# A change to a kernel

A Trainium2 kernel in raw Bass for eight cores. Each change is traced through the code before it is run; then its result is given, and at the end why.

## The inputs

From the reference program:

~~~python
kernel_name = 'mk_sandwich_d1_jaxref_1024_27425e'
def setup_inputs(seed: int = 0):
    np.random.seed(seed)
    _w = jnp.asarray
    def _L0_attn_setup():
        import jax, jax.numpy as jnp
        import numpy as np
        NUM_HEADS = 16
        WINDOW = 256
        def _sliding_window_attn(x, wq, wk, wv, wo):
            B, S, D = x.shape
            H, W = (NUM_HEADS, WINDOW)
            Dh = D // H
            nb = S // W
            def proj(w):
                y = (x @ w.T).reshape(B, nb, W, H, Dh)
                return y.transpose(0, 3, 1, 2, 4)
            q = proj(wq)
            k = proj(wk)
            v = proj(wv)
            zpad = jnp.zeros((B, H, 1, W, Dh), dtype=x.dtype)
            kpad = jnp.concatenate([zpad, k], axis=2)
            vpad = jnp.concatenate([zpad, v], axis=2)
            k2 = jnp.concatenate([kpad[:, :, :-1], kpad[:, :, 1:]], axis=3)
            v2 = jnp.concatenate([vpad[:, :, :-1], vpad[:, :, 1:]], axis=3)
            scores = jnp.einsum('bhjqd,bhjkd->bhjqk', q, k2) / jnp.sqrt(jnp.asarray(Dh, dtype=x.dtype))
            qi = jnp.arange(W)[:, None]
            ki = jnp.arange(2 * W)[None, :]
            band = (ki >= qi + 1) & (ki <= qi + W)
            kpos_ok = (jnp.arange(nb)[:, None, None] - 1) * W + ki[None] >= 0
            mask = band[None] & kpos_ok
            neg = jnp.finfo(scores.dtype).min
            scores = jnp.where(mask[None, None], scores, neg)
            attn = jax.nn.softmax(scores, axis=-1)
            out = jnp.einsum('bhjqk,bhjkd->bhjqd', attn, v2)
            out = out.transpose(0, 2, 3, 1, 4).reshape(B, S, D)
            return out @ wo.T
        key = jax.random.key(seed)
        k1, k2, k3, k4, k5 = jax.random.split(key, 5)
        B, S, D = (2, 4096, 1024)
        scale = 0.02
        return {'x': jax.random.normal(k1, (B, S, D), dtype=jnp.float32), 'wq': jax.random.normal(k2, (D, D), dtype=jnp.float32) * scale, 'wk': jax.random.normal(k3, (D, D), dtype=jnp.float32) * scale, 'wv': jax.random.normal(k4, (D, D), dtype=jnp.float32) * scale, 'wo': jax.random.normal(k5, (D, D), dtype=jnp.float32) * scale}
    _L0_attn_in = _L0_attn_setup()
    def _L0_ffn_setup():
        import jax, jax.numpy as jnp
        import numpy as np
        INPUT_SIZE = 1024
        OUTPUT_SIZE = 1024
        key = jax.random.key(seed)
        kx, kt, kp, ktn, kpn = jax.random.split(key, 5)
        x = jax.random.normal(kx, (8, 2048, INPUT_SIZE), dtype=jnp.float32)
        theta = jax.random.normal(kt, (INPUT_SIZE, OUTPUT_SIZE), dtype=jnp.float32) * 0.02
        phi = jax.random.normal(kp, (INPUT_SIZE, OUTPUT_SIZE), dtype=jnp.float32) * 0.02
        theta_noise = jax.random.normal(ktn, (INPUT_SIZE, OUTPUT_SIZE), dtype=jnp.float32) * 0.01
        phi_noise = jax.random.normal(kpn, (INPUT_SIZE, OUTPUT_SIZE), dtype=jnp.float32) * 0.01
        return {'x': x, 'theta': theta, 'phi': phi, 'theta_noise': theta_noise, 'phi_noise': phi_noise}
    _L0_ffn_in = _L0_ffn_setup()
    _d = {
        "L0_attn_x": _L0_attn_in["x"],
        "L0_attn_wq": _L0_attn_in["wq"],
        "L0_attn_wk": _L0_attn_in["wk"],
        "L0_attn_wv": _L0_attn_in["wv"],
        "L0_attn_wo": _L0_attn_in["wo"],
        "L0_ffn_theta": _L0_ffn_in["theta"],
        "L0_ffn_phi": _L0_ffn_in["phi"],
        "L0_ffn_theta_noise": _L0_ffn_in["theta_noise"],
        "L0_ffn_phi_noise": _L0_ffn_in["phi_noise"],
    }
    _x0 = _d["L0_attn_x"]
    _d["L0_attn_x"] = jax.random.normal(jax.random.fold_in(jax.random.key(seed), 1), (16, 2048, 1024), dtype=_x0.dtype)
    del _x0
    return _d
~~~

## The kernel

This version passes the check below. Parts that the changes do not touch are left out, as marked.

~~~python
import contextlib
import numpy as np
import concourse.bass as bass
import concourse.mybir as mybir
from concourse.bass_utils import run_bass_kernel_spmd
F32 = mybir.dt.float32
BF16 = mybir.dt.bfloat16
AF = mybir.ActivationFunctionType
ALU = mybir.AluOpType
AX = mybir.AxisListType
D = 1024
DH = 64
W = 256
KC = 8
HP = 8
NBLK = 8
SEQS = 2
NB = SEQS * NBLK
# ... lines 19 to 22 left out
LN_X, LN_O, LN_M = 24, 64, (104, 144)
K_, Q_, V_, O_ = range(4)
T1, T3, T2, T4 = range(4)
class Signal:
# ... lines 27 to 29 left out
    def tick(self, *key):
        self.value += 1
        self.counts[self.name, key] = self.value
        return self.sem, 1
    def land(self, *key):
        self.value += 16
        self.counts[self.name, key] = self.value
        return self.sem, 16
    def at(self, *key):
        return self, self.counts.get((self.name, key), 1) if self.draft else self.counts[self.name, key]
# ... lines 40 to 44 left out
    def wait_ge(self, *events):
        for signal, value in events:
            if value > self.past.get(signal.name, 0):
                self.past[signal.name] = value
                self.e.wait_ge(signal.sem, value)
def tiles(g, qs):
    return range(2 - qs, 3) if g % NBLK == 0 else range(3)
def work_order():
    out = []
    turn = {"d": 0, "s": 0, "banks": DB, "staged": True}
    later = []
# ... lines 56 to 60 left out
    def emit(stage, *a):
        if stage == "kq":
            g, m, which, half = a
            if half == 0:
                held["kq"] = dense_bank()
            out.append((stage, *a, held["kq"]))
        elif stage == "v":
            if a[2] == 0:
                held["v"] = (dense_bank(), dense_bank())
            out.append((stage, *a, held["v"]))
        elif stage == "o":
            g, tt, nh, third = a
            if third == 0:
# ... lines 74 to 80 stand in the diff
                held["f"] = dense_bank()
            out.append((stage, *a, held["f"]))
            if third == 2 and r == 1:
                root(b, tt, nh, nh == 1)
        elif stage == "scores":
            banks = [SB[(turn["s"] + e2) % 4] for e2 in range(2)]
            turn["s"] += 2
            out.append((stage, *a, banks))
        elif stage in ("p1", "p2", "p7"):
            out.append((stage, *a, dense_bank()))
            if stage == "p2" and a[1] == 1:
                root(a[0], 0, 0, False)
        else:
            out.append((stage, *a))
            if stage == "p5" and a[1] == 1:
                root(a[0], 1, 1, False)
            elif stage == "p4" and a[1] == 1:
                root(a[0], 1, 0, True)
            elif stage == "p3" and a[1] == 1:
                root(a[0], 0, 1, True)
# ... lines 101 to 111 left out
        for _ in range(min(n, len(steps))):
# ... lines 113 to 186 left out
    for g in range(NB):
        last = g == NB - 1
        for s in range(HP):
# ... lines 190 to 208 left out
            def nxt(stage, *a):
                if s < 7:
                    emit(stage, g, s + 1, *a)
                elif not last:
                    emit(stage, g + 1, 0, *a)
            def go(n):
                if later:
                    part(later.pop(0))
                run(dense, n)
            per = {4: [1, 1, 1, 1, 0], 5: [1, 1, 1, 1, 1], 6: [1, 1, 1, 1, 2],
                   7: [1, 2, 1, 1, 2]}.get(len(dense), [2, 2, 2, 2, 2])
            if len(dense) == 4 and s in (2, 3, 4, 5, 6):
                per = [1, 1, 1, 0, 1]
            nxt("scores", 0)
# ... lines 223 to 242 stand in the diff
                chunks = range((g - 1) * 16 // (NB - 2), min(g * 16 // (NB - 2), 16))
                for i in chunks:
                    later += trig_chunk(i)
                done = 5 if len(chunks) < 2 else 6
            if s == done:
                drain(later)
                emit("r_load", g)
            if s == (2 if last else done):
                later += x_norm(g + 2)
            if s == 7 and g == NB - 2:
# ... lines 253 to 255 left out
            if s == 6 and last:
                drain(later)
# ... lines 258 to 266 left out
    rows = rows_parts(2)
# ... lines 268 to 285 left out
    for b in range(2, NB):
        emit("res_load", b)
        rows = rows_parts(b + 1) if b + 1 < NB else []
# ... lines 289 to 294 left out
    drain(later)
    return out
def build(counts, draft):
    T = NB * W
    nc = bass.Bass("TRN2", target_bir_lowering=False, dynamic_dma_scratch_size=1024)
    x_d = nc.dram_tensor("x", [T, D], F32, kind="ExternalInput").ap()
    y_d = nc.dram_tensor("y", [T, D], F32, kind="ExternalOutput").ap()
    w_d = [nc.dram_tensor(n, [D, D], F32, kind="ExternalInput").ap() for n in ["wkT", "wqT", "wvT", "woT"]]
    tr_d = [[nc.dram_tensor(n, [D, D], F32, kind="ExternalInput").ap() for n in p]
# ... lines 304 to 307 left out
    x2_d = nc.dram_tensor("x2", [T, D], F32).ap()
    trig_d = nc.dram_tensor("trig", [2, 2, 128, KC * D], BF16).ap()
    sums_d = nc.dram_tensor("sums", [2, 2, 128, 8192], BF16).ap()
    with contextlib.ExitStack() as ctx:
        E = ctx.enter_context
        wreg = [E(nc.sbuf_tensor(f"wreg{i}", [128, 16384], BF16)) for i in range(4)]
        x_sb = E(nc.sbuf_tensor("x_sb", [128, 2048], F32))
        xth = E(nc.sbuf_tensor("xth", [128, 2048], BF16))
        xtl = E(nc.sbuf_tensor("xtl", [128, 2048], BF16))
# ... lines 317 to 327 stand in the diff
        cst = E(nc.sbuf_tensor("cst_s", [128, 8], F32))
        stats = E(nc.sbuf_tensor("stats", [128, 180], F32))
        bank = [E(nc.psum_tensor(f"pb{i}", [128, 512], F32)) for i in range(8)]
        def signal(name):
            return Signal(E(nc.semaphore(name)), name, counts, draft)
# ... lines 333 to 335 left out
        d_x, d_xt, d_trig, d_res, d_p = (signals(n, 2) for n in ["d_x", "d_xt", "d_trig", "d_res", "d_p"])
        d_y, d_sums = signals("d_y", 2), signals("d_sums", 2)
        d_wa, d_wb, d_turn = signals("d_wa", 6), signals("d_wb", 4), signals("d_turn", 4)
        pe_xt, pe_kq, pe_v, pe_o, pe_score, pe_av, pe_f, pe_prod = (
            signal(n) for n in ["pe_xt", "pe_kq", "pe_v", "pe_o", "pe_score", "pe_av", "pe_f", "pe_prod"])
        ve_own, ve_var, ve_xn, ve_xlo, ve_xtl, ve_wlo, ve_v, ve_top, ve_rec, ve_plo, ve_kq = (
            signal(n) for n in ["ve_own", "ve_var", "ve_xn", "ve_xlo", "ve_xtl", "ve_wlo", "ve_v", "ve_top", "ve_rec",
                                "ve_plo", "ve_kq"])
        ve_aolo, ve_on, ve_tsum, ve_quart, ve_tlo, ve_msum, ve_mn, ve_y, ve_sum, ve_low, ve_tot = (
            signal(n) for n in ["ve_aolo", "ve_on", "ve_tsum", "ve_quart", "ve_tlo", "ve_msum", "ve_mn", "ve_y",
                                "ve_sum", "ve_low", "ve_tot"])
        ac_xhi, ac_xth, ac_whi, ac_kq, ac_v, ac_exp, ac_mask, ac_aohi, ac_o, ac_sin, ac_thi, ac_sq, ac_root, ac_high, ac_keep = (
            signal(n) for n in ["ac_xhi", "ac_xth", "ac_whi", "ac_kq", "ac_v", "ac_exp", "ac_mask", "ac_aohi", "ac_o", "ac_sin",
                                "ac_thi", "ac_sq", "ac_root", "ac_high", "ac_keep"])
        po_rstd, po_prob, po_res, po_y, po_mn = (
            signal(n) for n in ["po_rstd", "po_prob", "po_res", "po_y", "po_mn"])
        order = work_order()
        def wh(r, kc, c0, n):
            return wreg[r][:, kc * 1024 + c0:kc * 1024 + c0 + n]
        def wl(r, kc, c0, n):
            return wreg[r][:, 8192 + kc * 1024 + c0:8192 + kc * 1024 + c0 + n]
# ... lines 357 to 371 stand in the diff
            return (kbf[:, h * 4096 + m * 512 + c0:h * 4096 + m * 512 + c0 + n] for h in range(2))
        def v_cols(g, tt, c0, n):
            return (vbf[:, (g % 2) * 4096 + h * 2048 + tt * 1024 + c0:
                        (g % 2) * 4096 + h * 2048 + tt * 1024 + c0 + n] for h in range(2))
        xts = [(xth[:], xtl[:]), (qbf[:, 0:2048], qbf[:, 2048:4096])]
# ... lines 377 to 379 left out
        def staged(which, c):
            if which == O_:
                return (r_sb[:], v_sb[:, 2048:4096])[c % 2], d_wa[4 + c % 2]
# ... lines 383 to 385 left out
            h = kc % 2
            return staged(O_, kc // 2)[0][:, h * 1024:(h + 1) * 1024]
        res = [f32w[:, 0:2048], f32w[:, 2048:4096]]
        sq, mg = f32w[:, 4096:6144], f32w[:, 6144:8192]
# ... lines 390 to 396 stand in the diff
        ta, tb = r_sb[:, 0:1024], r_sb[:, 1024:2048]
        quarter = [x_sb[:, i * 512:(i + 1) * 512] for i in range(4)]
        srow = [r_sb[:, i * 512:(i + 1) * 512] for i in range(4)]
        slo = r_sb[:].bitcast(BF16)
        def tail(b):
            return b == NB - 1
# ... lines 403 to 406 left out
        def ao_bank(s):
            return bank[AB][:] if s == 1 else bank[AB][:, (s % 2) * 256:(s % 2) * 256 + 256]
        def sync_program(e):
            sp = Issuer(e)
            def x_load(n):
                if n == 1:
                    sp.wait_ge(pe_xt.at(0))
                elif 1 < n < NB + 2:
                    sp.wait_ge(d_xt[0].now())
                elif n == NB + 2:
                    sp.wait_ge(d_xt[1].now())
                if n >= NB:
                    sp.wait_ge(d_x2.now())
                src, blk = (x_d, n) if n < NB else (x2_d, n - NB)
                for tt in range(2):
                    r0 = blk * W + tt * 128
                    e.dma_start(out=halves[tt], in_=src[r0:r0 + 128, :]).then_inc(*d_x[tt].land(n))
            def consts():
                e.dma_start(out=cst[:], in_=cst_d).then_inc(*d_const.land("cst"))
                e.dma_start(out=eye, in_=eye_d).then_inc(*d_const.land("eye"))
                e.dma_start(out=mask32, in_=mask_d).then_inc(*d_const.land("all"))
# ... lines 428 to 430 left out
            def w_load(which, c):
                stage, d_w = staged(which, c)
                if which == V_:
                    if c == 0:
                        sp.wait_ge(ac_whi.at(K_, "tile", 1), ve_wlo.at(K_, "tile", 1))
                    else:
                        sp.wait_ge(ac_whi.at(K_, c), ve_wlo.at(K_, c))
                if which == O_ and c >= 2:
                    k = 2 * (c - 2) + 1
                    sp.wait_ge(ac_whi.at(O_, "tile", k), ve_wlo.at(O_, "tile", k))
                src = w_d[which][c * 256:(c + 1) * 256, :].rearrange("(a p) d -> p a d", p=128)
                e.dma_start(out=stage.rearrange("p (a d) -> p a d", d=D), in_=src).then_inc(*d_w.land(which, c))
            def xt_rows(n):
                par = 1 if n == NB + 1 else 0
                if par:
                    sp.wait_ge(pe_score.at(NB - 1, 7, 1))
                else:
                    sp.wait_ge(ve_v.at(n - 1, 1, 1))
                sp.wait_ge(*(ac_xhi.at(n, i) for i in range(2)), *(ve_xlo.at(n, i) for i in range(2)))
                for tt in range(2):
                    for dst, src in zip(xts[par], (xnh[:, tt * 1024:(tt + 1) * 1024],
# ... lines 452 to 480 stand in the diff
                    *d_x2.land(g, tt))
            def r_free():
                sp.wait_ge(d_x2.now(), ve_wlo.at(O_, "tile", 7))
            chunk = {"last": None}
            def t_load(i):
                which, kc, c0 = i // 8, i % 8 // 2, i % 2 * 256
                r_free()
                if i > 0:
                    sp.wait_ge(ve_tlo.at(i - 1, 1))
                for n, dst in enumerate((ta, tb)):
                    for j in range(2):
                        r0 = (kc + 4 * j) * 128
                        src = tr_d[which][n][r0:r0 + 128, :].rearrange("p (j c) -> p j c", j=2)[:, :, c0:c0 + 256]
                        e.dma_start(out=dst[:, j * 512:(j + 1) * 512].rearrange("p (j c) -> p j c", j=2),
                                    in_=src).then_inc(*d_tin.land(i))
                chunk["last"] = i
            def t_store(i):
                which, kc, c0 = i // 8, i % 8 // 2, i % 2 * 256
                sp.wait_ge(ac_thi.at(i, 0), ve_tlo.at(i, 0))
                for n in range(2):
                    for j in range(2):
                        o = (kc + 4 * j) * D
                        dst = trig_d[which, n, :, o:o + D].rearrange("p (j c) -> p j c", j=2)[:, :, c0:c0 + 256]
                        src = obf[:, n * 1024 + j * 512:n * 1024 + (j + 1) * 512].rearrange("p (j c) -> p j c", j=2)
                        e.dma_start(out=dst, in_=src).then_inc(*d_tout.land(i, 0))
            def s_store(i):
                which, kc, c0 = i // 8, i % 8 // 2, i % 2 * 256
                sp.wait_ge(ac_thi.at(i, 1), ve_tlo.at(i, 1))
                for n in range(2):
                    dst = sums_d[which, n].rearrange("p (q k) -> p q k", q=4)[
                        :, :, kc * 512 + c0:kc * 512 + c0 + 256]
                    src = obf[:, n * 1024:(n + 1) * 1024].rearrange("p (q c) -> p q c", q=4)
                    e.dma_start(out=dst, in_=src).then_inc(*d_tout.land(i, 1))
            def r_load(g):
# ... lines 515 to 526 left out
            def sums_load(r):
                if r == 1:
                    sp.wait_ge(pe_av.at(NB - 1, 7))
                else:
                    sp.wait_ge(pe_o.at(NB - 1, 1, 1))
                for n in range(2):
                    e.dma_start(out=sums[r][n], in_=sums_d[r, n]).then_inc(*d_sums[r].land())
            def res_load(b):
                if b == 0:
                    sp.wait_ge(ve_v.at(NB - 1, 1, 1))
                if b > 1:
                    sp.wait_ge(d_y[b % 2].now())
# ... lines 539 to 542 left out
            def m_app(b, tt):
                r0 = b * W + tt * 128
                for h, done in ((0, ve_y), (1, po_y)):
                    sp.wait_ge(done.at(b, tt))
# ... lines 547 to 549 left out
            def r_turn_a(b):
                dah, dal = qrt[b % 2][0]
                if b < 4:
                    sp.wait_ge(pe_o.at(NB - 1, 1, 1))
                else:
                    sp.wait_ge(pe_prod.at(b - 2, "p3", 0), pe_prod.at(b - 2, "p3", 1))
                sp.wait_ge(ac_high.at(b, "a"), ve_low.at(b, "a"), ac_high.at(b, "a2"), ve_low.at(b, "a2"))
                for n, (c, w) in enumerate(((0, 1024), (1024, 512))):
                    for dst, src in ((dah, xnh), (dal, xlo)):
                        e.dma_start_transpose(out=dst[:, c:c + w].rearrange("p (k t) -> p k t", t=128),
                                              in_=src[:, c:c + w]).then_inc(*d_turn[n].land(b))
            def r_turn_s(b, q):
# ... lines 562 to 568 stand in the diff
                if b + 1 < NB:
                    sp.wait_ge(d_turn[0].now(), d_turn[1].now())
                    for tt in range(2):
                        r0 = (b + 1) * W + tt * 128
                        e.dma_start(out=halves[tt], in_=x2_d[r0:r0 + 128, :]).then_inc(*d_x[tt].land(NB + b + 1))
            def last_row(b):
                r0 = b * W
                for h in (1, 0):
                    sp.wait_ge(ve_y.at(b, "last", h))
# ... lines 578 to 585 stand in the diff
                if stage in stages:
                    stages[stage](*a)
            sp.wait_ge(d_y[0].now(), d_y[1].now())
        def tensor_program(e):
            pe = Issuer(e)
# ... lines 591 to 598 left out
            def wait_xt(n, f):
                if n < 1:
                    pe.wait_ge(ac_xth.at(n, f), ve_xtl.at(n, f))
                else:
                    pe.wait_ge(d_xt[1 if n == NB + 1 else 0].at(n))
# ... lines 604 to 681 left out
            def scores(g, hp, qs, banks):
                j0 = g % NBLK == 0
                c0 = tiles(g, qs)[0] * 128
# ... lines 685 to 694 left out
                for a, z, buf, tk in pieces:
                    terms = three(*q_cols(hp, qs * 128, 128), *k_cols(hp, buf * 256 + tk, z - a))
                    for n, (q, k) in enumerate(terms):
                        for e2 in range(2):
                            rows = slice(64 * e2, 64 * e2 + 64)
# ... lines 700 to 703 left out
            def attend(g, hp):
                b, h0 = AB, (hp % 2) * 256
                pe.wait_ge(d_p[0].at(g, hp), d_p[1].at(g, hp))
                pe.wait_ge(ve_v.at(g, hp // 4, 1))
                take(b)
                plan = [(g, 0, (0, 2), (1, 1)), (g, 1, (1, 2))]
                if g % NBLK > 0:
                    plan = [(g - 1, 1, (0, 1), (1, 0)), plan[0], (g - 1, 0, (0, 0)), plan[1]]
                for n, (gv, tt, *places) in enumerate(plan):
                    for i in range(3):
                        for e2 in range(2):
                            vh, vl = v_cols(gv, tt, (2 * hp + e2) * DH, DH)
                            lv, low = ((vh, 0), (vh, 1), (vl, 0))[i]
                            (qs, p) = places[0]
                            t0 = pt_tile(low, e2, qs, p)
                            if len(places) == 2:
                                rp = pt[:, t0:t0 + 12:11, :]
                                out = bank[b][64 * e2:64 * e2 + 64, h0:h0 + 256].rearrange("p (a b) -> p a b", b=128)
                            else:
                                rp = pt[:, t0, :]
                                out = bank[b][64 * e2:64 * e2 + 64, h0 + qs * 128:h0 + qs * 128 + 128]
                            t = e.matmul(out, lv, rp, start=(n == 0 and i == 0), stop=(n == len(plan) - 1 and i == 2))
                t.then_inc(*pe_av.tick(g, hp))
                if hp > 0:
                    read_out[b] = ve_aolo.at(g, hp)
# ... lines 729 to 800 left out
        def vector_program(e):
            ve = Issuer(e)
            def own(t, *more):
                t.then_inc(*ve_own.tick())
                ve.wait_ge(ve_own.now())
            def bn(src, base, i):
                for h in range(2):
                    o = base + i * 12 + h * 6
                    t = e.bn_stats(stats[:, o:o + 6], src[:, h * 512:(h + 1) * 512])
                return t
# ... lines 811 to 818 left out
            def normed(dst, src, base, i):
                return e.tensor_scalar(dst, src, stats[:, base + 24 + 2 * i:base + 25 + 2 * i],
                                       stats[:, base + 30 + i:base + 31 + i], op0=ALU.subtract, op1=ALU.mult)
            def low(dst, src, hi):
                return e.scalar_tensor_tensor(dst, src, 1.0, hi, op0=ALU.mult, op1=ALU.subtract)
# ... lines 824 to 876 left out
            def x_app(n, i):
                ve.wait_ge(po_rstd.at("x", n))
                normed(halves[i], halves[i], LN_X, i).then_inc(*ve_xn.tick(n, i))
            def x_low(n, i):
                ve.wait_ge(ac_xhi.at(n, i))
                low(xlo[:, i * 2048:i * 2048 + 1024], halves[i], xnh[:, i * 1024:(i + 1) * 1024]).then_inc(
                    *ve_xlo.tick(n, i))
            def v(g, nh, k2, banks):
                if k2 < 3:
                    return
                for tt in range(2):
                    hi, lo = v_cols(g, tt, nh * 512, 512)
                    ve.wait_ge(ac_v.at(g, nh, tt))
                    low(lo, bank[banks[tt]][:], hi).then_inc(*ve_v.tick(g, nh, tt))
            def scores(g, hp, qs, banks):
                c0 = tiles(g, qs)[0] * 128
                col = (hp % 2) * 12 + qs * 6
                ve.wait_ge(pe_score.at(g, hp, qs))
                ve.wait_ge(ac_mask.at())
                for e2 in range(2):
                    sc = bank[banks[e2]][:, c0:384]
                    if c0 == 0:
                        edge = bank[banks[e2]][:, 0:512].rearrange("p (a b) -> p a b", b=256)[:, :, 0:128]
                        medge = mask[:].rearrange("p (a b) -> p a b", b=128)
                    else:
                        edge, medge = bank[banks[e2]][:, 256:384], mask[:, 128:256]
                    own(e.tensor_tensor(edge, edge, medge, ALU.add))
                    e.tensor_reduce(stats[:, col + e2:col + e2 + 1], sc, axis=AX.X, op=ALU.max,
                                    negate=True).then_inc(*ve_top.tick(g, hp, qs, e2))
            def recip(g, hp, qs):
                col = (hp % 2) * 12 + qs * 6
                ve.wait_ge(ac_exp.at(g, hp, qs, 1))
# ... lines 909 to 919 stand in the diff
                ve.wait_ge(ac_aohi.at(g, s))
                if g > 0:
                    ve.wait_ge(pe_o.at(g - 1, 1, 1))
# ... lines 923 to 933 stand in the diff
                    t = e.scalar_tensor_tensor(ta, ta, HALF_PI_REST, tb, op0=ALU.add, op1=ALU.add)
                else:
                    t = e.tensor_add(ta, ta, tb)
                t.then_inc(*ve_tsum.tick(i))
# ... lines 938 to 952 left out
            def t_low(i, n):
                ve.wait_ge(ac_thi.at(i, n))
                low(obf[:, 1024:2048], (tb, ta)[n], obf[:, 0:1024]).then_inc(*ve_tlo.tick(i, n))
# ... lines 956 to 968 left out
            def m_app(b, tt):
                ve.wait_ge(po_rstd.at("m", b, tt))
                row = tt * 1024
                for h in (1, 0):
# ... lines 973 to 976 left out
                    else:
# ... lines 978 to 980 left out
                        e.tensor_tensor(rh, rh, mh, ALU.add).then_inc(*ve_y.tick(b, tt))
# ... lines 982 to 987 left out
            def s_free(b):
                if b == 2:
                    ve.wait_ge(d_x2.at(NB - 1, 1))
                else:
                    ve.wait_ge(d_turn[2].at(b - 1), d_turn[3].at(b - 1))
            def r_sums(b, q):
                a11, a12, a21, a22 = quarter
                if q == 0:
                    ve.wait_ge(ve_xn.at(NB + b, 1))
# ... lines 997 to 1003 left out
            def r_low_a(b):
                ve.wait_ge(ac_high.at(b, "a"), ve_sum.at(b, 1))
                low(xlo[:, 0:1024], halves[0], xnh[:, 0:1024]).then_inc(*ve_low.tick(b, "a"))
            def r_low_a2(b):
                ve.wait_ge(ac_high.at(b, "a2"), ve_low.at(b, "a"))
                low(xlo[:, 1024:1536], quarter[3], xnh[:, 1024:1536]).then_inc(*ve_low.tick(b, "a2"))
            def r_low_s(b, q):
                c = slice(q * 1024, (q + 1) * 1024)
# ... lines 1012 to 1018 stand in the diff
                    ve.wait_ge(ve_msum.at(b - 1, tt, nh))
                elif nh == 0:
                    ve.wait_ge(ve_y.at(b - 1, tt))
                else:
                    ve.wait_ge(po_y.at(b - 1, tt))
            def total(b, r, name, held, tt, nh, prod):
# ... lines 1025 to 1027 left out
                e.tensor_tensor(part_of(r, tt, nh), bank[in_bank[r, name]][:], hold[n], ALU.add).then_inc(
# ... lines 1029 to 1075 left out
        def scalar_program(e):
            ac = Issuer(e)
            def copy(dst, src, **k):
                return e.activation(dst, src, AF.Copy, **k)
# ... lines 1080 to 1088 left out
            def wk_split(kc):
                ac.wait_ge(d_wa[(0, 5)[kc]].at("tile", kc))
                copy(wreg[K_][:, kc * 1024:(kc + 1) * 1024], f32o[:, kc * 1024:(kc + 1) * 1024]).then_inc(
                    *ac_whi.tick(K_, "tile", kc))
            def w_split(which, c):
                stage, d_w = staged(which, c)
                ac.wait_ge(d_w.at(which, c))
                if which == V_:
                    ac.wait_ge(ve_wlo.at(Q_, 3))
                copy(wreg[which][:, c * 2048:(c + 1) * 2048], stage).then_inc(*ac_whi.tick(which, c))
            def wo_hi(kc):
                ac.wait_ge(staged(O_, kc // 2)[1].at(O_, kc // 2), ve_wlo.at(V_, 3))
                copy(wreg[O_][:, kc * 1024:(kc + 1) * 1024], wo_stage(kc)).then_inc(*ac_whi.tick(O_, "tile", kc))
            def kq_out(which, g, m, b):
                ac.wait_ge(pe_kq.at(which, g, m))
                if g > 0:
                    ac.wait_ge(pe_score.at(g - 1, m, 1))
                hi, _ = k_cols(m, (g % 2) * 256, 256) if which == K_ else q_cols(m, 0, 256)
                copy(hi, bank[b][:, 0:256], scale=(1.0, 0.125)[which]).then_inc(*ac_kq.tick(which, g, m))
# ... lines 1108 to 1113 left out
            def v(g, nh, k2, banks):
                if k2 < 3:
                    return
                for tt in range(2):
                    hi, _ = v_cols(g, tt, nh * 512, 512)
                    ac.wait_ge(pe_v.at(g, nh, 3, tt))
# ... lines 1120 to 1158 stand in the diff
                ac.wait_ge(ve_tsum.at(i))
                if i < 8:
                    t = e.activation(tb, ta, AF.Sin, bias=cst[:, 0:1], scale=1.0)
                else:
                    t = e.activation(tb, ta, AF.Sin)
                t.then_inc(*ac_sin.tick(i))
            def t_high(i, n):
                if n == 0:
                    ac.wait_ge(ac_sin.at(i))
# ... lines 1168 to 1173 stand in the diff
            def s_store(i):
                o_user["at"] = d_tout.at(i, 1)
            def part_free(b, r, tt, nh):
                if b > 0:
                    ac.wait_ge((ve_y, po_y)[nh].at(b - 1, tt) if r else ve_msum.at(b - 1, tt, nh))
            def f(b, tt, nh, r, third, k):
                if third == 2:
                    ac.wait_ge(pe_f.at(b, tt, nh, r))
                    part_free(b, r, tt, nh)
                    e.activation(part_of(r, tt, nh), bank[k][:], AF.Square).then_inc(*ac_sq.tick(b, r, tt, nh))
            def m_root(b, tt, nh):
                m = part_of(1, tt, nh)
                ac.wait_ge(ve_msum.at(b, tt, nh))
                e.activation(m, m, AF.Sqrt).then_inc(*ac_root.tick(b, tt, nh))
            def high(dst, src, b, *key):
                copy(dst, src).then_inc(*ac_high.tick(b, *key))
            def r_high_a(b):
                ac.wait_ge(ve_xn.at(NB + b, 0))
                if b == 2:
                    ac.wait_ge(d_xt[1].at(NB + 1))
                else:
                    ac.wait_ge(d_turn[1].at(b - 1))
                    ac.wait_ge(d_turn[0].at(b - 1))
                high(xnh[:, 0:1024], halves[0], b, "a")
            def r_high_a2(b):
                ac.wait_ge(ve_xn.at(NB + b, 1))
                high(xnh[:, 1024:1536], quarter[3], b, "a2")
            def r_high_s(b, q):
                c = slice(q * 1024, (q + 1) * 1024)
                ac.wait_ge(ve_sum.at(b, q))
                if b == 2:
# ... lines 1205 to 1211 stand in the diff
                ac.wait_ge(pe_prod.at(b, prod, r))
                if n in hold_user:
                    ac.wait_ge(hold_user[n])
                copy(hold[n], bank[in_bank[r, bank_name]][:]).then_inc(*ac_keep.tick(b, name, r))
            def square(b, r, tt, nh):
                part = part_of(r, tt, nh)
                ac.wait_ge(ve_tot.at(b, r, tt, nh))
# ... lines 1219 to 1224 left out
            def p7(b, r, k):
                in_bank[r, "b"] = k
                if tail(b):
                    ac.wait_ge(d_turn[0].at(b), d_turn[1].at(b))
# ... lines 1229 to 1238 left out
            def p3(b, r):
                ac.wait_ge(pe_prod.at(b, "p3", r))
                part_free(b, r, 0, 1)
                e.activation(part_of(r, 0, 1), bank[in_bank[r, "a"]][:], AF.Square).then_inc(*ac_sq.tick(b, r, 0, 1))
            def p3_part(b, q):
                c = slice(q * 256, (q + 1) * 256)
                ac.wait_ge(pe_prod.at(b, "p3_part", q))
                part_free(b, 1, 0, 1)
                e.activation(part_of(1, 0, 1)[:, c], bank[in_bank[1, "a"]][:, c], AF.Square).then_inc(
                    *ac_sq.tick(b, "part", q))
            def p3_norm(b, q):
                m = part_of(1, 0, 1)[:, q * 256:(q + 1) * 256]
                ac.wait_ge(ve_msum.at(b, "part", q))
# ... lines 1252 to 1258 stand in the diff
                      "p3_norm": p3_norm}
            for stage, *a in order:
                if stage in stages:
                    stages[stage](*a)
        def gpsimd_program(e):
            po = Issuer(e)
            def rstd(base, n, *key):
                po.wait_ge(ve_var.at(*key), d_const.at("all"))
                e.tensor_tensor(stats[:, base + 30:base + 30 + n], stats[:, base + 28:base + 28 + n],
                                cst[:, 2:2 + n], ALU.pow).then_inc(*po_rstd.tick(*key))
            def norm_first():
                rstd(LN_X, 1, "x", 0, 0)
                rstd(LN_O, 1, "x", 0, 1)
            def x_rstd(n):
                rstd(LN_X, 2, "x", n)
            def r_rstd(b):
                rstd(LN_X, 2, "x", NB + b)
            def o_stat(g, tt):
                rstd(LN_O, 1, "o", g, tt)
            def m_stat(b, tt, nh, fin):
                if fin:
                    rstd(LN_M[tt], 1, "m", b, tt)
# ... lines 1281 to 1296 stand in the diff
                e.tensor_tensor(res[b % 2][:, c], res[b % 2][:, c], mg[:, c], ALU.add).then_inc(*po_y.tick(b, tt))
            def last_row(b):
                o = LN_M[0]
                rstd(o, 1, "last", b)
                mh = mg[:, 0:512]
                po.wait_ge(po_rstd.at("last", b))
                e.tensor_scalar(mh, mh, stats[:, o + 24:o + 25], stats[:, o + 30:o + 31], op0=ALU.subtract,
                                op1=ALU.mult).then_inc(*po_mn.tick(b))
            stages = {"norm_first": norm_first, "x_rstd": x_rstd, "r_rstd": r_rstd, "o_stat": o_stat,
                      "m_stat": m_stat, "soft": soft, "o_app": o_app, "m_app": m_app, "last_row": last_row}
# ... lines 1307 to 1309 left out
        block = E(nc.Block())
        @block.sync
        def _(e):
            sync_program(e)
        @block.tensor
        def _(e):
            tensor_program(e)
        @block.vector
        def _(e):
            vector_program(e)
        @block.scalar
        def _(e):
            scalar_program(e)
        @block.gpsimd
        def _(e):
# ... lines 1325 to 1375 left out
~~~

## The check

Each version is built for the chip and then run in the instruction-level simulator with its race detector on. The run must end, and the outputs must be finite and agree with the reference within bounds. A version can fail by a data race, a semaphore race, a deadlock, NaN or inf, wrong values, a read of memory that it has not written, or a refusal by the build. The simulator fills memory that was never written with NaN and refuses most reads of bytes that still belong to an earlier tile. The race detector takes semaphore waits and drains, with what follows from them, as order. Queue order serves between TensorE's matmuls and transposes, except in the row-tile case below; on another engine it does not order a compute instruction's write after an earlier compute instruction's read, whatever the distance. It also counts as data races, when nothing orders them, two engines on one PSUM bank and 32-partition quadrant, reads included; two matmuls from different row tiles of one tiling mode into one bank and quadrant; and two Pool instructions in which different Q7 cores both read or both write the same 16 partitions, the cores being counted from each operand's start partition. A wait on an engine's compute instruction covers its earlier compute instructions. Most reads of SBUF or PSUM bytes last written under another tensor's name are refused, padding included.

## Change 1, to the kernel above

~~~diff
--- before.py
+++ after.py
@@ -74,7 +74,7 @@
                 held["o"] = dense_bank()
             out.append((stage, *a, held["o"]))
             if third == 2 and nh == 1:
-                later.extend([("o_stat", g, tt), ("o_app", g, tt)])
+                later.extend([("o_stat", g, tt), ("o_app", g, tt), ("o_store", g, tt)])
         elif stage == "f":
             b, tt, nh, r, third = a
             if third == 0:
@@ -223,20 +223,22 @@
             go(per[0])
             nxt("scores", 1)
             nxt("recip", 0)
+            nxt("soft", 0, 0)
             go(per[1])
-            nxt("soft", 0, 0)
+            nxt("recip", 1)
+            nxt("soft", 0, 1)
+            go(per[2])
             emit("attend", g, s)
-            nxt("recip", 1)
-            go(per[2])
-            nxt("soft", 0, 1)
             nxt("soft", 1, 0)
+            nxt("soft", 1, 1)
             if s == 0:
                 emit("xt_rows", g + 1)
-            if s > 0:
+            go(per[3])
+            if s > 1:
                 emit("attend_out", g, s)
-            go(per[3])
-            nxt("soft", 1, 1)
             go(per[4])
+            if s == 1:
+                emit("attend_out", g, s)
             if s == 0:
                 emit("x_load", g + 2)
             if s == 2 and g > 0:
@@ -317,11 +319,11 @@
         q_sb = E(nc.sbuf_tensor("q_sb", [128, 2048], F32))
         k_sb = E(nc.sbuf_tensor("k_sb", [128, 4096], F32))
         v_sb = E(nc.sbuf_tensor("v_sb", [128, 4096], F32))
-        p_sb = E(nc.sbuf_tensor("p_sb", [128, 1920], F32))
+        p_sb = E(nc.sbuf_tensor("p_sb", [128, 1152], F32))
+        phl = E(nc.sbuf_tensor("phl", [128, 3072], BF16))
         pt_sb = E(nc.sbuf_tensor("pt_sb", [128, 1536], F32))
         aoh = E(nc.sbuf_tensor("aoh", [128, 2048], BF16))
         aol = E(nc.sbuf_tensor("aol", [128, 2048], BF16))
-        o_sb = E(nc.sbuf_tensor("o_sb", [128, 1024], F32))
         r_sb = E(nc.sbuf_tensor("r_sb", [128, 2048], F32))
         xnh = E(nc.sbuf_tensor("xnh", [128, 2048], BF16))
         mask = E(nc.sbuf_tensor("mask_s", [128, 256], BF16))
@@ -357,15 +359,27 @@
         def three(hi_a, lo_a, hi_b, lo_b):
             return [(hi_a, hi_b), (hi_a, lo_b), (lo_a, hi_b)]
         eye, mask32 = pt_sb[:, 0:128], pt_sb[:, 128:384]
-        qbf, obf, kbf, vbf = (t[:].bitcast(BF16) for t in (q_sb, o_sb, k_sb, v_sb))
+        qbf, kbf, vbf = (t[:].bitcast(BF16) for t in (q_sb, k_sb, v_sb))
         pbf, ptbf, wbf = p_sb[:].bitcast(BF16), pt_sb[:].bitcast(BF16), wreg[3][:]
+        obf, xn32 = xnh[:], xnh[:].bitcast(F32)
+        shf = pbf[:, 0:2048]
         pt = ptbf.rearrange("p (t c) -> p t c", c=128)
-        def unit(e2, qs):
-            return qs * 960 + e2 * 576
+        def serial(g, hp, qs, e2):
+            return (g * HP + hp) * 4 + qs * 2 + e2
+        def unit(g, hp, qs, e2):
+            return serial(g, hp, qs, e2) % 3 * 384
+        def unit_before(g, hp, qs, e2):
+            n = serial(g, hp, qs, e2) - 3
+            return n // 32, n // 4 % 8, n // 2 % 2, n % 2
         def split(e2, qs):
-            return qs * 1920 + (768, 384)[e2], qs * 1920 + (0, 1152)[e2]
+            return qs * 1536 + e2 * 384, qs * 1536 + 768 + e2 * 384
         def pt_tile(low, e2, qs, p):
-            return qs * 12 + (6 if low == e2 else 0) + e2 * 3 + p
+            return qs * 12 + low * 6 + e2 * 3 + p
+        def before(g, hp):
+            n = g * HP + hp - 1
+            return n // HP, n % HP
+        def o_buf(g):
+            return xn32 if g < NB - 1 else p_sb[:, 0:1024]
         def q_cols(m, c0, n):
             return (qbf[:, h * 2048 + m * 256 + c0:h * 2048 + m * 256 + c0 + n] for h in range(2))
         def k_cols(m, c0, n):
@@ -390,7 +404,7 @@
         def part_of(r, tt, nh):
             o = tt * 1024 + nh * 512
             return (sq, mg)[r][:, o:o + 512]
-        qrt = [((pbf[:, 0:1536], pbf[:, 1536:3072]), (aoh[:], aol[:])),
+        qrt = [((phl[:, 0:1536], phl[:, 1536:3072]), (aoh[:], aol[:])),
                ((ptbf[:, 0:1536], ptbf[:, 1536:3072]), (xth[:], xtl[:]))]
         sums = [(wbf[:, 0:8192], wbf[:, 8192:16384]), (kbf, vbf)]
         hold = [v[:, i * 512:(i + 1) * 512] for v, n in ((q_sb, 4), (x_sb, 2)) for i in range(n)]
@@ -452,29 +466,26 @@
                                                    xlo[:, tt * 2048:tt * 2048 + 1024])):
                         dst = dst.rearrange("p (k t) -> p k t", t=256)[:, :, tt * 128:(tt + 1) * 128]
                         e.dma_start_transpose(out=dst, in_=src).then_inc(*d_xt[par].land(n))
-            read_pt = {"by": None}
             def soft(g, hp, qs, e2):
                 if e2 == 0:
                     return
                 c0 = tiles(g, qs)[0] * 128
                 sp.wait_ge(po_prob.at(g, hp, qs, 1))
-                if read_pt["by"]:
-                    sp.wait_ge(pe_av.at(*read_pt["by"]))
+                if g + hp > 0:
+                    sp.wait_ge(pe_av.at(*before(g, hp)))
                 for block in range(2):
                     if block:
                         sp.wait_ge(ve_plo.at(g, hp, qs, 1))
-                    src, t0 = qs * 1920 + block * 768, qs * 12 + block * 6
+                    src, t0 = qs * 1536 + block * 768, qs * 12 + block * 6
                     if c0 == 0:
-                        e.dma_start_transpose(out=pt[:, t0:t0 + 6, :], in_=pbf[:, src:src + 768]).then_inc(
+                        e.dma_start_transpose(out=pt[:, t0:t0 + 6, :], in_=phl[:, src:src + 768]).then_inc(
                             *d_p[qs].land(g, hp))
                     else:
                         for j in range(2):
                             e.dma_start_transpose(
                                 out=pt[:, t0 + 3 * j + c0 // 128:t0 + 3 * j + 3, :],
-                                in_=pbf[:, src + j * 384 + c0:src + (j + 1) * 384]).then_inc(*d_p[qs].land(g, hp))
-            def attend(g, hp):
-                read_pt["by"] = (g, hp)
-            def o_app(g, tt):
+                                in_=phl[:, src + j * 384 + c0:src + (j + 1) * 384]).then_inc(*d_p[qs].land(g, hp))
+            def o_store(g, tt):
                 r0 = g * W + tt * 128
                 sp.wait_ge(po_res.at(g, tt))
                 e.dma_start(out=x2_d[r0:r0 + 128, :], in_=r_sb[:, tt * 1024:(tt + 1) * 1024]).then_inc(
@@ -562,7 +573,7 @@
                 dsh, dsl = qrt[b % 2][1]
                 c = slice(q * 1024, (q + 1) * 1024)
                 sp.wait_ge(ac_high.at(b, "s", q), ve_low.at(b, "s", q))
-                for dst, src in ((dsh, obf), (dsl, slo)):
+                for dst, src in ((dsh, shf), (dsl, slo)):
                     e.dma_start_transpose(out=dst[:, c].rearrange("p (k t) -> p k t", t=128),
                                           in_=src[:, c]).then_inc(*d_turn[2 + q].land(b))
             def r_next(b):
@@ -578,8 +589,8 @@
                     e.dma_start(out=y_d[r0:r0 + 128, h * 512:(h + 1) * 512],
                                 in_=res[b % 2][:, h * 512:(h + 1) * 512]).then_inc(*d_y[b % 2].land(b, 0, h))
             stages = {"x_load": x_load, "consts": consts, "wk_tile": wk_tile, "w_load": w_load, "xt_rows": xt_rows,
-                      "soft": soft, "attend": attend,
-                      "o_app": o_app, "t_load": t_load, "t_store": t_store, "s_store": s_store, "r_load": r_load,
+                      "soft": soft,
+                      "o_store": o_store, "t_load": t_load, "t_store": t_store, "s_store": s_store, "r_load": r_load,
                       "trig_load": trig_load, "sums_load": sums_load, "res_load": res_load, "m_app": m_app,
                       "r_turn_a": r_turn_a, "r_turn_s": r_turn_s, "r_next": r_next, "last_row": last_row}
             for stage, *a in order:
@@ -909,11 +920,13 @@
                 e.reciprocal(stats[:, col + 4:col + 6], stats[:, col + 2:col + 4]).then_inc(*ve_rec.tick(g, hp, qs))
             def soft(g, hp, qs, e2):
                 c0 = tiles(g, qs)[0] * 128
-                u, (h, l) = unit(e2, qs), split(e2, qs)
+                u, (h, l) = unit(g, hp, qs, e2), split(e2, qs)
                 col = (hp % 2) * 12 + qs * 6
                 ve.wait_ge(po_prob.at(g, hp, qs, e2))
-                e.scalar_tensor_tensor(pbf[:, l + c0:l + 384], p_sb[:, u + c0:u + 384],
-                                       stats[:, col + 4 + e2:col + 5 + e2], pbf[:, h + c0:h + 384], op0=ALU.mult,
+                if g + hp > 0:
+                    ve.wait_ge(d_p[qs].at(*before(g, hp)))
+                e.scalar_tensor_tensor(phl[:, l + c0:l + 384], p_sb[:, u + c0:u + 384],
+                                       stats[:, col + 4 + e2:col + 5 + e2], phl[:, h + c0:h + 384], op0=ALU.mult,
                                        op1=ALU.subtract).then_inc(*ve_plo.tick(g, hp, qs, e2))
             def attend_out(g, s):
                 c = ao_cols(s)
@@ -923,11 +936,11 @@
                 low(aol[:, c], ao_bank(s), aoh[:, c]).then_inc(*ve_aolo.tick(g, s))
             def o_stat(g, tt):
                 ve.wait_ge(ac_o.at(g, tt, 1))
-                own(bn(o_sb[:], LN_O, 0))
+                own(bn(o_buf(g), LN_O, 0))
                 variance(LN_O, 1, "o", g, tt)
             def o_app(g, tt):
                 ve.wait_ge(po_rstd.at("o", g, tt))
-                normed(o_sb[:], o_sb[:], LN_O, 0).then_inc(*ve_on.tick(g, tt))
+                normed(o_buf(g), o_buf(g), LN_O, 0).then_inc(*ve_on.tick(g, tt))
             def t_sum(i):
                 ve.wait_ge(d_tin.at(i))
                 if i < 8:
@@ -1012,7 +1025,7 @@
                 ve.wait_ge(ac_high.at(b, "s", q), ve_sum.at(b, 1))
                 if q == 1:
                     ve.wait_ge(ve_low.at(b, "s", 0))
-                low(slo[:, c], r_sb[:, c], obf[:, c]).then_inc(*ve_low.tick(b, "s", q))
+                low(slo[:, c], r_sb[:, c], shf[:, c]).then_inc(*ve_low.tick(b, "s", q))
             in_bank = {}
             def part_free(b, r, tt, nh):
                 if r == 0:
@@ -1120,39 +1133,41 @@
                     if g > 0:
                         ac.wait_ge(pe_av.at(g - 1, 4 * nh + 3), ve_wlo.at(O_, "tile", 7))
                     copy(hi, bank[banks[tt]][:]).then_inc(*ac_v.tick(g, nh, tt))
+            o_user = {"at": None, "rows": None}
+            def o_free():
+                if o_user["at"]:
+                    ac.wait_ge(o_user["at"])
+            def xt_rows(n):
+                o_user["rows"] = d_xt[0 if n <= NB else 1].at(n)
             def x_high(n, i):
                 ac.wait_ge(ve_xn.at(n, i))
                 if n > 1:
                     ac.wait_ge(d_xt[0].at(n - 1))
+                o_free()
                 copy(xnh[:, i * 1024:(i + 1) * 1024], halves[i]).then_inc(*ac_xhi.tick(n, i))
-            moved = {}
             def scores(g, hp, qs, banks):
                 c0 = tiles(g, qs)[0] * 128
                 col = (hp % 2) * 12 + qs * 6
                 for e2 in range(2):
-                    u = unit(e2, qs)
+                    u = unit(g, hp, qs, e2)
                     ac.wait_ge(ve_top.at(g, hp, qs, e2))
-                    if qs in moved:
-                        ac.wait_ge(moved[qs])
+                    if serial(g, hp, qs, e2) > 2:
+                        ac.wait_ge(ve_plo.at(*unit_before(g, hp, qs, e2)))
                     e.activation(p_sb[:, u + c0:u + 384], bank[banks[e2]][:, c0:384], AF.Exp,
                                  bias=stats[:, col + e2:col + e2 + 1], scale=1.0,
                                  accum_out=stats[:, col + 2 + e2:col + 3 + e2]).then_inc(*ac_exp.tick(g, hp, qs, e2))
-            def soft(g, hp, qs, e2):
-                moved[qs] = d_p[qs].at(g, hp)
             def attend_out(g, s):
                 ac.wait_ge(pe_av.at(g, s))
                 if g > 0:
                     ac.wait_ge(pe_o.at(g - 1, 1, 1))
                 copy(aoh[:, ao_cols(s)], ao_bank(s)).then_inc(*ac_aohi.tick(g, s))
-            o_user = {"at": None}
-            def o_free():
-                if o_user["at"]:
-                    ac.wait_ge(o_user["at"])
             def o(g, tt, nh, third, b):
                 if third == 2:
                     ac.wait_ge(pe_o.at(g, tt, nh))
                     o_free()
-                    copy(o_sb[:, nh * 512:(nh + 1) * 512], bank[b][:]).then_inc(*ac_o.tick(g, tt, nh))
+                    if g < NB - 1:
+                        ac.wait_ge(o_user["rows"])
+                    copy(o_buf(g)[:, nh * 512:(nh + 1) * 512], bank[b][:]).then_inc(*ac_o.tick(g, tt, nh))
             def o_app(g, tt):
                 o_user["at"] = po_res.at(g, tt)
             def t_sin(i):
@@ -1168,6 +1183,7 @@
                 else:
                     ac.wait_ge(ve_quart.at(i, 2))
                 o_free()
+                ac.wait_ge(o_user["rows"])
                 copy(obf[:, 0:1024], (tb, ta)[n]).then_inc(*ac_thi.tick(i, n))
             def t_store(i):
                 o_user["at"] = d_tout.at(i, 0)
@@ -1205,7 +1221,7 @@
                     ac.wait_ge(d_x2.at(NB - 1, 1))
                 else:
                     ac.wait_ge(d_turn[2].at(b - 1), d_turn[3].at(b - 1))
-                high(obf[:, c], r_sb[:, c], b, "s", q)
+                high(shf[:, c], r_sb[:, c], b, "s", q)
             in_bank, hold_user = {}, {}
             def keep(b, r, bank_name, name, prod):
                 n = hold_of(b, name, r)
@@ -1252,7 +1268,7 @@
                 e.activation(m, m, AF.Sqrt).then_inc(*ac_root.tick(b, "part", q))
             stages = {"consts": consts, "xt_first": xt_first, "wk_split": wk_split,
                       "w_split": w_split, "wo_hi": wo_hi, "first_kq": first_kq, "kq": kq, "v": v, "x_high": x_high,
-                      "scores": scores, "soft": soft, "attend_out": attend_out, "o": o,
+                      "scores": scores, "xt_rows": xt_rows, "attend_out": attend_out, "o": o,
                       "o_app": o_app, "t_sin": t_sin, "t_high": t_high, "t_store": t_store, "s_store": s_store,
                       "f": f, "m_root": m_root, "r_high_a": r_high_a, "r_high_a2": r_high_a2, "r_high_s": r_high_s,
                       "p1": p1, "p2": p2, "p3": p3, "p4": p4, "p5": p5, "p6": p6, "p7": p7, "p3_part": p3_part,
@@ -1281,16 +1297,16 @@
             def soft(g, hp, qs, e2):
                 c0 = tiles(g, qs)[0] * 128
                 col = (hp % 2) * 12 + qs * 6
-                u, (h, _) = unit(e2, qs), split(e2, qs)
+                u, (h, _) = unit(g, hp, qs, e2), split(e2, qs)
                 po.wait_ge(ve_rec.at(g, hp, qs))
-                if e2 == 1:
-                    po.wait_ge(ve_plo.at(g, hp, qs, 0))
-                e.tensor_scalar(pbf[:, h + c0:h + 384], p_sb[:, u + c0:u + 384], stats[:, col + 4 + e2:col + 5 + e2],
+                if g + hp > 0:
+                    po.wait_ge(d_p[qs].at(*before(g, hp)))
+                e.tensor_scalar(phl[:, h + c0:h + 384], p_sb[:, u + c0:u + 384], stats[:, col + 4 + e2:col + 5 + e2],
                                 1.0, op0=ALU.mult, op1=ALU.mult).then_inc(*po_prob.tick(g, hp, qs, e2))
             def o_app(g, tt):
                 r = r_sb[:, tt * 1024:(tt + 1) * 1024]
                 po.wait_ge(ve_on.at(g, tt), d_r.at(g))
-                e.tensor_tensor(r, r, o_sb[:], ALU.add).then_inc(*po_res.tick(g, tt))
+                e.tensor_tensor(r, r, o_buf(g), ALU.add).then_inc(*po_res.tick(g, tt))
             def m_app(b, tt):
                 c = slice(tt * 1024 + 512, tt * 1024 + 1024)
                 po.wait_ge(ve_mn.at(b, tt), d_res[b % 2].at(b))
~~~

### Trace

1. Hunks in order.
 - `later.extend` gains `("o_store", g, tt)`.
 - The loop moves `soft` and `recip` ahead of `attend`. It emits `attend_out` after `go(per[3])`, and after `go(per[4])` for s = 1.
 - `p_sb` shrinks to 1152 columns, `phl` [128,3072] BF16 is new, and `o_sb` is gone.
 - `obf` becomes `xnh[:]`; `xn32` is `xnh` as F32; `shf` is `pbf[:, 0:2048]`.
 - `unit` rotates over three 384-column slots, and `split` and `pt_tile` get new layouts. `o_buf` is `xn32`, or `p_sb[:, 0:1024]` for g = 15.
 - `qrt[0][0]` moves to `phl`.
 - SP: `soft` waits on `before(g, hp)` and reads `phl`; `o_app` becomes `o_store`; `r_turn_s` reads `shf`.
 - VectorE: `soft` gains a `d_p` wait; `bn`, `normed` and `r_low_s` get new operands.
 - ScalarE: `o_free` moves up, `xt_rows` records `o_user["rows"]`, exp waits on `ve_plo` instead of `moved`, and `o` and `t_high` wait on rows.
 - Pool: `soft` drops its `ve_plo` wait and gains `d_p`; `o_app` reads `o_buf(g)`.

2. Space. Bytes per partition change by −3072 (`p_sb`), +6144 (`phl`) and −4096 (`o_sb`), a net −1024. No overflow comes from this.

3. Slots of `p_sb`. `serial` for (0,0,0,0) is 0, (0,0,0,1) is 1, (0,0,1,0) is 2 and (0,0,1,1) is 3. The last reuses slot 0 and waits `ve_plo.at(*unit_before)` with n = 0, so (0,0,0,0). For g=1, hp=0, qs=0, e2=0 serial is 32 and n = 29, giving 29//32=0, 7, 0, 1; slots 32%3=2 and 29%3=2 agree. The last serial 511 takes n = 508, which is (15,7,0,0). `ve_plo` follows `po_prob` in VectorE's `soft`, so both readers are done. The slot end is 2*384+384 = 1152. The reuse is closed.

4. Does exp on three slots deadlock? `scores(h,1)` e2=1 needs `ve_plo(h,0,0)`. In the loop VectorE runs the tops of `scores` 1, then `recip` 0, then `soft(0,0)`, and none of these needs the blocked exp. `recip` 1, which does need it, comes after `soft(0,0)`. Pool needs `ve_rec(h,0)` and `d_p[0]` of the pair before; SP emitted that one iteration earlier, and it needs an older `attend` and that earlier pair's own `po_prob` and `ve_plo`. The loop closes. The prologue that emits hp=0 of g=0 is in left-out lines. If it placed `recip` 1 before `soft(0,0)`, the order would cycle; nothing printed shows that.

5. The `phl` layout. hi is at qs*1536 + e2*384 and lo is 768 further. SP block 0 reads 768 columns at qs*1536 into tiles qs*12..+5, and block 1 the lo half into +6..+11. `pt_tile` = qs*12 + low*6 + e2*3 + p agrees. In `attend`, places (0,2),(1,1) give a distance of 12+1−2 = 11, and (0,1),(1,0) also 11, which matches `t0:t0+12:11`. With c0 = 128 or 256 the per-j transposes start at t0+3j+c0//128, and `attend` skips the unfilled tiles at g%8 = 0.

6. Order on `phl` and `pt`. Pool overwrites hi after `d_p[qs].at(*before)`; block 1 of that transfer was issued after `ve_plo(...,1)`, so VectorE's read of hi is past too. VectorE's lo write has the same wait. SP's wait `po_prob(...,1)` covers e2=0 as well. `pt` has one buffer, and `pe_av.at(*before(g, hp))` guards it. `d_p` is waited at a pair's full count; the next pair's transfers go out only after `pe_av`, which needed that count, so no partial count can satisfy it. All transposes leave SP, so there is one stream.

7. The removed ScalarE `moved` wait protected `p_sb` from the transposes. They now read `phl`, so `ve_plo` is enough. Pool's dropped `ve_plo` wait protected overlapping hi/lo ranges, which are now disjoint.

8. `stats` columns. `recip` for hp rewrites col+4 that VectorE's `soft` of hp−2 read. `recip` waits `ac_exp(hp)`, and that exp waited on a later `ve_plo`, so the write is ordered.

9. `xnh` shared between x rows and o. `o` waits `o_free` and `o_user["rows"]`. With rows = `d_xt.at(g+2)` for output o(g), every transpose reading `xnh` has landed, and those were issued after `ve_xlo`. `x_high` waits `o_free`, the last of `po_res(g,1)` or `d_tout.at(i,1)`, with FIFO `later` keeping o, trig and x_norm in that order. `t_low` writes only after `ac_thi`, which carries both waits.

10. Is rows fresh when `o(g−1)` third 2 is emitted in block g? `x_high(g+1)` came late in block g−1, and `xt_rows(g+1)` is emitted at s=0 after three `go` calls. If o's first third 2 came inside those three, it would overwrite untransposed x rows. The dense lists are left out. SP's `xt_rows` waits `ve_v.at(g,1,1)`, so v work fits best at the front of s=0. With two steps per `go` at most six steps precede `xt_rows`; four v steps plus two o steps reach only third 1. This is plausible, but no printed line proves it.

11. Moved `attend_out`. At s=1 ScalarE waits `pe_o(g−1,1,1)`; issuing it after `go(per[4])` gives the o steps more room. `attend(g,2)` comes later and takes bank AB after `ve_aolo(g,1)`. No cycle appears there. SP's `o_store` comes behind `o_app`, whose `po_res` it waits for, and before any `t_load`, whose `r_free` uses `d_x2.now()`.

12. The tail. For g = 15, o goes to `p_sb[:, 0:1024]`. `pe_o` follows `ve_aolo(15,7)`, `pe_av`, `d_p` and hence every softmax reader; both halves are written before `bn`. `shf` lies on the same bytes, and `r_high_s(2)` waits `d_x2.at(NB-1, 1)`, which follows `po_res(15,1)`. `r_turn_a` writes `phl` after `pe_o(15,1,1)`. `x_high(17)` waits `d_xt[0].at(16)` and `po_res(14,1)`; `r_high_a(2)` waits `d_xt[1].at(17)`. Tensor names stay the same under bitcast, so no foreign-name read arises.

13. Weighing. No printed line shows a fault. The riskiest new access is the `o` copy into `xn32` over x rows, closed by `ac.wait_ge(o_user["rows"])` provided `xt_rows` comes first in the left-out dense order; if not, a race or wrong values would follow. Second is the prologue's `recip` order, a possible deadlock. The forecast is a pass.

Verdict before the run: it passes the check (chance of passing: 69 in 100).

### Result

The version passed the check. It also gave the right result on a Trainium2 chip.

## Why change 1 passed

A near version failed with a data race:

~~~text
RaceCondition: Single-core race (core 0)
WRITE(pt_sb) without proper synchronization with prior op READ(pt_sb) which is PE instruction #513, but this WRITE is only synchronized with PE instructions through #484. The current op is SDMA packets on HWDGE queue of SP (qSPDynamicHW) engines 0,1,2,3,4,5,6,7,8,9,10,11,12,13,14,15 (#30 on engine 0).
Prior Instruction I-2896 :  PE Matmult out=[dt.float32@pb7_set:[[512, 64], [1, 256]]] in=[dt.bfloat16@pt_sb_set+256:[[3072, 128], [1408, 2], [1, 128]], dt.bfloat16@v_sb_set+2048:[[8192, 128], [1, 64]]] start_tensor_calc=False stop_tensor_calc=False tile_size=(128, 64) tile_position=(0, 0) 
[cut]
~~~

From that version to this one:

~~~diff
--- before.py
+++ after.py
@@ -224,6 +224,6 @@
             nxt("scores", 1)
             nxt("recip", 0)
+            nxt("soft", 0, 0)
             go(per[1])
-            nxt("soft", 0, 0)
             nxt("recip", 1)
             nxt("soft", 0, 1)
@@ -467,5 +467,4 @@
                         dst = dst.rearrange("p (k t) -> p k t", t=256)[:, :, tt * 128:(tt + 1) * 128]
                         e.dma_start_transpose(out=dst, in_=src).then_inc(*d_xt[par].land(n))
-            read_pt = {"by": None}
             def soft(g, hp, qs, e2):
                 if e2 == 0:
@@ -473,6 +472,6 @@
                 c0 = tiles(g, qs)[0] * 128
                 sp.wait_ge(po_prob.at(g, hp, qs, 1))
-                if read_pt["by"]:
-                    sp.wait_ge(pe_av.at(*read_pt["by"]))
+                if g + hp > 0:
+                    sp.wait_ge(pe_av.at(*before(g, hp)))
                 for block in range(2):
                     if block:
@@ -487,6 +486,4 @@
                                 out=pt[:, t0 + 3 * j + c0 // 128:t0 + 3 * j + 3, :],
                                 in_=phl[:, src + j * 384 + c0:src + (j + 1) * 384]).then_inc(*d_p[qs].land(g, hp))
-            def attend(g, hp):
-                read_pt["by"] = (g, hp)
             def o_store(g, tt):
                 r0 = g * W + tt * 128
@@ -593,5 +590,5 @@
                                 in_=res[b % 2][:, h * 512:(h + 1) * 512]).then_inc(*d_y[b % 2].land(b, 0, h))
             stages = {"x_load": x_load, "consts": consts, "wk_tile": wk_tile, "w_load": w_load, "xt_rows": xt_rows,
-                      "soft": soft, "attend": attend,
+                      "soft": soft,
                       "o_store": o_store, "t_load": t_load, "t_store": t_store, "s_store": s_store, "r_load": r_load,
                       "trig_load": trig_load, "sums_load": sums_load, "res_load": res_load, "m_app": m_app,
~~~

The softmax transposes fill a single `pt`, so `soft` for a pair may write only after `attend` of the pair before has read it. Moving `soft(0, 1)` of the next pair ahead of `emit("attend", g, s)` put this at risk. `sp.wait_ge(pe_av.at(*before(g, hp)))` keeps it right: it names the preceding pair by arithmetic, whatever the emission order.

The near version waited on `read_pt["by"]`, set when `attend` is emitted. With `soft(0, 1)` emitted first, it still named an older pair, or none. Its message shows a write to `pt_sb` ordered only through PE instruction #484, against a read by #513. That read starts at element 256, tile 2, with step 1408 = 11 × 128, the place pair (0,2),(1,1). The `v_sb` offset 2048 is the low half at column 0, so `hp` is 0; likely it is `attend(0, 0)`, and the writer the transpose for pair (0, 1), whose `c0` of 256 also reaches tile 2.

In the kernel before the change `attend` was emitted before `soft(0, 1)`, so `read_pt["by"]` named the right pair. The rule, from the code and the checker's message: a DMA write needs a wait that covers the last PE read. This version also gave the right result on the chip.

The trace in hindsight. The forecast was right. Step 6 decided it: one `pt` buffer, guarded by `pe_av.at(*before(g, hp))`, the line the near version lacked. It did not say why the old `read_pt` record would fail under the new order, and step 13 ranked other accesses as riskier. Step 7 is false in one point: in the old `split` the hi and lo ranges were already disjoint. Pool's `ve_plo` wait kept the hi of `e2` = 1 (for `qs` = 0, BF16 columns 384 to 767, the bytes of F32 columns 192 to 383) off the exp values of `e2` = 0, which VectorE still had to read. Its conclusion stands, because hi now lies in `phl`, apart from `p_sb`. Step 10 rested on the left-out dense order, step 4 on the left-out prologue, and step 12 on the left-out PE lines behind `pe_o`. The pass settles the doubts of steps 4 and 10 for the simulator, and the correct chip run agrees.

To carry over. When a write into a single buffer is moved ahead of the emission of the read it must follow, check that its wait names that read by index and not by a record of the last one emitted.
